# A change to a kernel

A Trainium2 kernel in raw Bass. Each change is traced through the code before it is run; then its result is given, and at the end why.

## The inputs

From the reference program:

~~~python
kernel_name = 'mk_early_fusion_d1_tok_img1024_r4_94bd29'
~~~

The reference program's inputs, by name, type and shape:

~~~text
x: float32 [32, 3, 96, 96]
txt: float32 [32, 32, 256]
L0_tok_W: float32 [256, 768]
L0_tok_b: float32 [256]
L0_tok_pos_embd: float32 [1, 36, 256]
L0_attn_Wqkv: float32 [768, 256]
L0_attn_Wg: float32 [16, 256]
L0_attn_bg: float32 [16]
L0_attn_Wb: float32 [16, 256]
L0_attn_bb: float32 [16]
L0_attn_Wout: float32 [256, 256]
L0_ffn_router_w: float32 [256, 8]
L0_ffn_w1: float32 [8, 256, 256]
L0_ffn_w2: float32 [8, 256, 256]
L0_ffn_shared_gate_up: float32 [256, 512]
L0_ffn_shared_down: float32 [256, 256]
L0_ffn_shared_gate_w: float32 [256, 1]
~~~

## The kernel

This version passes the check below. Parts that the changes do not touch are left out, as marked.

~~~python
from contextlib import ExitStack
import concourse.bass as bass
from concourse import mybir
F32 = mybir.dt.float32
U32 = mybir.dt.uint32
ALU = mybir.AluOpType
ACT = mybir.ActivationFunctionType
AX = mybir.AxisListType
P = 128
B = 32
D = 256
KD = D // P
H, DH = 16, 16
PATCHES, TXT = 36, 32
T = PATCHES + TXT
STEPS = P // B
TILES = T // STEPS
PATCH_TILES = PATCHES // STEPS
PD = 768
KP = PD // P
HG = 4
GH = H // HG
GW = GH * DH
GC = 3 * GW + 2 * GH
E = 8
F = 256
EPS_LN = 1e-5
EPS_N2 = 1e-24
BANK = 512
MOVES = 16 * 4
assert STEPS == HG == 4
def fused_block(nc, patches, txt, w_patch, patch_bias, w_qkvg, gate_bias, w_out, w_router, w_up, w_down,
                w_shared_up, w_shared_down, selector, identity, out):
    with ExitStack() as ctx:
        def sb(name, shape, dt=F32):
            return ctx.enter_context(nc.sbuf_tensor(name, shape, dt))
        def sem(name):
            return ctx.enter_context(nc.semaphore(name))
        wp = sb("wp", [P, KP, D])
        pbias = sb("pbias", [STEPS + 1, PATCH_TILES, D])
        sel = sb("sel", [STEPS + 1, P])
        wq = sb("wq", [P, KD, HG * GC])
        gbias = sb("gbias", [P, 2 * GH])
        wo = sb("wo", [P, KD, D])
        wr = sb("wr", [P, KD, E + 1])
        wu = sb("wu", [P, E, KD, F])
        wd = sb("wd", [P, E, KD, D])
        wsu = sb("wsu", [P, KD, 2 * F])
        wsd = sb("wsd", [P, KD, D])
        ident = sb("ident", [P, P])
        minus_half = sb("minus_half", [P, 2 * GH * STEPS])
        iota8 = sb("iota8", [P, E])
        xin = sb("xin", [P, 2, KP, P])
        h_all = sb("h_all", [P, TILES, D])
        xn = sb("xn", [P, D])
        xT = sb("xT", [P, KD, P])
        qkvg = sb("qkvg", [P, HG * GC])
        rin = sb("rin", [P, 2, STEPS, GC])
        sq = sb("sq", [P, STEPS, 2 * GW])
# ... lines 60 to 72 left out
        S = sb("S", [P, 2, GH, DH, DH])
# ... lines 74 to 113 left out
        acc = sb("acc", [P, 2, D])
        qkvg_dram = nc.dram_tensor("qkvg_dram", [2, P, HG * GC], F32).ap()
        o_dram = nc.dram_tensor("o_dram", [2, P, STEPS * GW], F32).ap()
        bank = [ctx.enter_context(nc.psum_tensor(f"bank{i}", [P, BANK], F32)) for i in range(5)]
        oq = ctx.enter_context(nc.psum_tensor("oq", [P, STEPS, GH * DH], F32))
        decayed = ctx.enter_context(nc.psum_tensor("decayed", [P, GH, DH, DH], F32))
        ld_patch, ld_attn, ld_txt, ld_router, ld_up, ld_down, ld_shared = (
            sem(n) for n in ("ld_patch", "ld_attn", "ld_txt", "ld_router", "ld_up", "ld_down", "ld_shared"))
        xin_in, rin_in, otok_in, acc_free, qkvg_out, o_out = (
            [sem(f"{n}{k}") for k in range(2)]
            for n in ("xin_in", "rin_in", "otok_in", "acc_free", "qkvg_out", "o_out"))
        const_ready = sem("const_ready")
        pe_h, pe_xT, pe_qkv, pe_oT, pe_wout, pe_x2T, pe_router, pe_up, pe_gu, pe_down, pe_oq = (
            sem(n) for n in ("pe_h", "pe_xT", "pe_qkv", "pe_oT", "pe_wout", "pe_x2T", "pe_router", "pe_up", "pe_gu",
                             "pe_down", "pe_oq"))
        act_h, act_xT, act_qkv, act_oT, act_x2T, act_hs, act_sg, act_sq, act_gt, act_t9, act_decay, act_xn, act_x2n = (
            sem(n) for n in ("act_h", "act_xT", "act_qkv", "act_oT", "act_x2T", "act_hs", "act_sg", "act_sq",
                             "act_gt", "act_t9", "act_decay", "act_xn", "act_x2n"))
        pool_rstd1, pool_rstd2, pool_inv, pool_qprod, pool_folded, pool_prep, pool_o2 = (
            sem(n) for n in ("pool_rstd1", "pool_rstd2", "pool_inv", "pool_qprod", "pool_folded", "pool_prep",
                             "pool_o2"))
        (dve_st1, dve_st2, dve_h1, dve_gz, dve_n2, dve_n2c, dve_gates, dve_kqr, dve_kq, dve_prod, dve_rsum,
         dve_u, dve_outer, dve_state, dve_o1, dve_o, dve_logits, dve_z9, dve_route, dve_comb, dve_acc,
         dve_gu, dve_gsum) = (
            sem(n) for n in ("dve_st1", "dve_st2", "dve_h1", "dve_gz", "dve_n2", "dve_n2c", "dve_gates", "dve_kqr",
                             "dve_kq", "dve_prod", "dve_rsum", "dve_u", "dve_outer", "dve_state", "dve_o1", "dve_o",
                             "dve_logits", "dve_z9", "dve_route", "dve_comb", "dve_acc", "dve_gu", "dve_gsum"))
        block = ctx.enter_context(nc.Block())
        def stages(i):
            return {"A": 0 <= i + 2 < TILES, "patch": 0 <= i + 2 < PATCH_TILES, "B": 0 <= i + 1 < TILES,
                    "R": 0 <= i < TILES, "O": 0 <= i - 1 < TILES, "M": 0 <= i - 2 < TILES}
        FIRST, LAST = -2, TILES + 1
        def run(eng, body):
            def peeled(first, last):
                for i in range(first, last):
                    body(i, i % 2, stages(i), lambda off: (i + off) // 2)
            def pairs(first, last):
                with eng.Fori(0, (last - first) // 2) as pair:
                    for n in range(2):
                        c = first + n
                        body(pair * 2 + c, c % 2, stages(c), lambda off: pair + (c + off) // 2)
            peeled(FIRST, 3)
            pairs(3, PATCH_TILES - 2)
            pairs(PATCH_TILES - 2, TILES - 2)
            peeled(TILES - 2, LAST + 1)
        bank_order = [
            [("x2T", "M", -2, act_x2T, 1, 1), ("router", "M", -2, dve_logits, 1, 1), ("xT", "A", 2, act_xT, 1, 1),
             ("oT", "O", -1, act_oT, 1, 1), ("qkv1", "A", 2, act_qkv, 2, 2), ("gu", "M", -2, dve_gu, 1, 1)],
            [("up2", "M", -2, act_hs, 4, 3), ("up3", "M", -2, act_hs, 4, 4), ("down2", "M", -2, dve_acc, 5, 3),
             ("downS", "M", -2, dve_acc, 5, 5)],
            [("up0", "M", -2, act_hs, 4, 1), ("wout", "O", -1, dve_h1, 1, 1), ("qkv0", "A", 2, act_qkv, 2, 1)],
            [("h", "patch", 2, act_h, 1, 1), ("up1", "M", -2, act_hs, 4, 2), ("down1", "M", -2, dve_acc, 5, 2)],
            [("down0", "M", -2, dve_acc, 5, 1), ("down3", "M", -2, dve_acc, 5, 4)],
        ]
        bank_of = {group[0]: n for n, order in enumerate(bank_order) for group in order}
        def take(pe, name, i, st, before):
            for b, order in enumerate(bank_order):
                names = [g[0] for g in order]
                if name in names:
                    at = names.index(name)
                    back = [(g, 0, st) for g in reversed(order[:at])] + [(g, -1, before) for g in reversed(order)]
                    for (_, stage, off, s, per, nth), turn, live in back:
                        if live[stage]:
                            pe.wait_ge(s, (i + (off + turn)) * per + nth)
                            break
                    return bank[b]
        @block.sync
        def _(sp):
            sp.dma_start(wp[:], w_patch).then_inc(ld_patch, 16)
            sp.dma_start(pbias[:], patch_bias).then_inc(ld_patch, 16)
            sp.dma_start(sel[:], selector).then_inc(ld_patch, 16)
            sp.dma_start(xin[:, 0], patches[0]).then_inc(xin_in[0], 16)
            sp.dma_start(ident[:], identity).then_inc(ld_attn, 16)
            sp.dma_start(wq[:], w_qkvg).then_inc(ld_attn, 16)
            sp.dma_start(gbias[:], gate_bias).then_inc(ld_attn, 16)
            sp.dma_start(wo[:], w_out).then_inc(ld_attn, 16)
            sp.dma_start(wr[:], w_router).then_inc(ld_router, 16)
            sp.dma_start(wu[:], w_up).then_inc(ld_up, 16)
            sp.dma_start(wd[:], w_down).then_inc(ld_down, 16)
            sp.dma_start(wsu[:], w_shared_up).then_inc(ld_shared, 16)
            sp.dma_start(wsd[:], w_shared_down).then_inc(ld_shared, 16)
            sp.dma_start(h_all[:, PATCH_TILES:TILES], txt).then_inc(ld_txt, 16)
            def body(i, par, st, half):
                if st["O"]:
                    sp.wait_ge(dve_o, i)
                    sp.dma_start(o_dram[1 - par], og[:]).then_inc(o_out[1 - par], 16)
                    sp.wait_ge(o_out[1 - par], (half(-1) + 1) * 16)
                    for s in range(STEPS):
                        sp.dma_start(otok[s * B:(s + 1) * B],
                                     o_dram[1 - par, :, s * GW:(s + 1) * GW].rearrange("(g b) c -> b g c", g=HG))\
                          .then_inc(otok_in[1 - par], 16)
                if st["patch"]:
                    if not isinstance(i, int) or i > FIRST:
                        sp.wait_ge(pe_h, i + 2)
                    sp.dma_start(xin[:, 1 - par], patches[i + 3]).then_inc(xin_in[1 - par], 16)
                if st["A"]:
                    sp.wait_ge(act_qkv, (i + 3) * 2)
                    sp.dma_start(qkvg_dram[par], qkvg[:]).then_inc(qkvg_out[par], 16)
                if st["A"]:
                    if not isinstance(i, int) or i >= 0:
                        sp.wait_ge(pool_qprod, (i + 1) * STEPS)
                    sp.wait_ge(qkvg_out[par], (half(2) + 1) * 16)
                    for g in range(HG):
                        sp.dma_start(rin[g * B:(g + 1) * B, par],
                                     qkvg_dram[par, :, g * GC:(g + 1) * GC].rearrange("(s b) c -> b s c", s=STEPS))\
                          .then_inc(rin_in[par], 16)
                if st["M"]:
                    sp.wait_ge(dve_acc, (i - 1) * 5)
                    sp.dma_start(out[i - 2], acc[:, par]).then_inc(acc_free[par], 16)
            run(sp, body)
            for k in range(2):
                sp.wait_ge(acc_free[k], 16 + 16 * ((TILES + 1 - k) // 2))
        @block.tensor
        def _(pe):
            def matmuls(dst, pairs, done=None):
                for n, (l, r) in enumerate(pairs):
                    mm = pe.matmul(dst, l, r, start=(n == 0), stop=(n == len(pairs) - 1))
                if done is not None:
                    mm.then_inc(done, 1)
            def body(i, par, st, half):
                before = stages(i - 1) if isinstance(i, int) else st
                first = isinstance(i, int) and i == FIRST
                def up(k):
                    dst = take(pe, f"up{k}", i, st, before)
                    if isinstance(i, int) and i == 2:
                        pe.wait_ge(ld_up, 16)
                    for e in range(2):
                        for f in range(KD):
                            c = (e * KD + f) * P
                            matmuls(dst[:, c:c + P],
                                    [(wu[:, 2 * k + e, d, f * P:(f + 1) * P], x2T[:, par, d, :]) for d in range(KD)],
                                    pe_up if (e, f) == (1, KD - 1) else None)
                def down(k):
                    dst = take(pe, f"down{k}", i, st, before)
                    if isinstance(i, int) and i == 2:
                        pe.wait_ge(ld_down, 16)
                    pe.wait_ge(act_hs, (i - 2) * 4 + k + 1)
                    for e in range(2):
                        matmuls(dst[:, e * D:(e + 1) * D],
                                [(hs[:, k, e, f, :], wd[:, 2 * k + e, f, :]) for f in range(KD)],
                                pe_down if e else None)
                def turned(name, s, src):
                    dst = take(pe, name, i, st, before)
                    for d in range(KD):
                        tr = pe.transpose(dst[:, d * P:(d + 1) * P], src[:, d * P:(d + 1) * P], ident[:])
                    tr.then_inc(s, 1)
                def read_out(tile, pair):
                    pe.wait_ge(pool_folded, tile * STEPS + 2 * pair + 2)
                    if pair == 0 and (not isinstance(i, int) or i >= 1):
                        pe.wait_ge(dve_o1, tile)
                    matmuls(oq[:, 2 * pair:2 * pair + 2, :].rearrange("p s c -> p (s c)"),
                            [(ident[:], folded[:, pair].rearrange("p s c j -> p (s c) j")[:, :, j])
                             for j in range(DH // 2)], pe_oq)
                if st["M"]:
                    pe.wait_ge(act_x2n, i - 1)
                    turned("x2T", pe_x2T, x2n)
                    dst = take(pe, "router", i, st, before)
                    if isinstance(i, int) and i == 2:
                        pe.wait_ge(ld_router, 16)
                    pe.wait_ge(act_x2T, i - 1)
                    matmuls(dst[:, 0:E + 1], [(x2T[:, par, d, :], wr[:, d, :]) for d in range(KD)], pe_router)
                if st["patch"]:
                    dst = take(pe, "h", i, st, before)
                    if first:
                        pe.wait_ge(ld_patch, 48)
                    pe.wait_ge(xin_in[par], (half(2) + 1) * 16)
                    pe.matmul(dst[:, 0:D], sel[:], pbias[:, i + 2, :], start=True, stop=False)
                    for d in range(KP):
                        mm = pe.matmul(dst[:, 0:D], xin[:, par, d, :], wp[:, d, :], start=False, stop=(d == KP - 1))
                    mm.then_inc(pe_h, 1)
                if st["M"]:
                    up(0)
                    up(1)
                if st["O"]:
                    read_out(i - 1, 1)
                if st["M"]:
                    down(0)
                    up(2)
                    down(1)
                if st["A"]:
                    if first:
                        pe.wait_ge(ld_attn, 64)
                    pe.wait_ge(act_xn, i + 3)
                    turned("xT", pe_xT, xn)
                if st["O"]:
                    pe.wait_ge(otok_in[1 - par], (half(-1) + 1) * MOVES)
                    turned("oT", pe_oT, otok)
                if st["M"]:
                    up(3)
                if st["O"]:
                    dst = take(pe, "wout", i, st, before)
                    pe.wait_ge(act_oT, i)
                    matmuls(dst[:, 0:D], [(oT[:, d, :], wo[:, d, :]) for d in range(KD)], pe_wout)
                if st["R"]:
                    read_out(i, 0)
                if st["A"]:
                    pe.wait_ge(act_xT, i + 3)
                    cols = HG * GC // 2
                    for n in range(2):
                        dst = take(pe, f"qkv{n}", i, st, before)
                        matmuls(dst[:, 0:cols], [(xT[:, d, :], wq[:, d, n * cols:(n + 1) * cols]) for d in range(KD)],
                                pe_qkv)
                if st["M"]:
                    down(2)
                    dst = take(pe, "gu", i, st, before)
                    if isinstance(i, int) and i == 2:
                        pe.wait_ge(ld_shared, 32)
                    for f in range(2 * KD):
                        matmuls(dst[:, f * P:(f + 1) * P],
                                [(wsu[:, d, f * P:(f + 1) * P], x2T[:, par, d, :]) for d in range(KD)],
                                pe_gu if f == 2 * KD - 1 else None)
                    down(3)
                    dst = take(pe, "downS", i, st, before)
                    pe.wait_ge(dve_gu, i - 1)
                    matmuls(dst[:, 0:D], [(hsh[:, f, :], wsd[:, f, :]) for f in range(KD)], pe_down)
            run(pe, body)
        @block.scalar
        def _(act):
            act.preload_act_table_set("silu_and_others")
            def body(i, par, st, half):
                def decay(s):
                    act.wait_ge(dve_state, i * STEPS + s + 1)
                    if s == 0:
                        act.wait_ge(dve_gates, i + 1)
                    for g in range(GH):
                        act.activation(decayed[:, g], S[:, (s + 1) % 2, g], ACT.Copy,
                                       scale=gates[:, par, s, 0, g:g + 1]).then_inc(act_decay, 1)
                def hidden(k):
                    act.wait_ge(pe_up, (i - 2) * 4 + k + 1)
                    if not isinstance(i, int) or i >= 3:
                        act.wait_ge(pe_down, (i - 3) * 5 + k + 1)
                    act.activation(hs[:, k].rearrange("p e f t -> p (e f t)"), bank[bank_of[f"up{k}"]][:], ACT.Silu)\
                       .then_inc(act_hs, 1)
                def evacuate(name, dst, waited, count, done):
                    act.wait_ge(waited, count)
                    act.activation(dst, bank[bank_of[name]][:, 0:D], ACT.Copy).then_inc(done, 1)
                def normalised(which, dst, src, ready, count, done):
                    act.wait_ge(ready, count)
                    if which == 0:
                        act.activation(carried[:], shift[:, 0], ACT.Copy)
                    act.activation(dst, src, ACT.Identity, bias=shift[:, which], scale=rstd[:, which]).then_inc(done, 1)
                if st["M"]:
                    evacuate("x2T", x2T[:, par].rearrange("p d t -> p (d t)"), pe_x2T, i - 1, act_x2T)
                if st["patch"]:
                    evacuate("h", h_all[:, i + 2, :], pe_h, i + 3, act_h)
                if st["M"]:
                    hidden(0)
                    hidden(1)
                if st["R"]:
                    decay(0)
                if st["B"]:
                    act.wait_ge(rin_in[1 - par], (half(1) + 1) * MOVES)
                    if not isinstance(i, int) or i >= 0:
                        act.wait_ge(dve_n2, i + 1)
                    act.activation(sq[:], rin[:, 1 - par, :, 0:2 * GW], ACT.Square).then_inc(act_sq, 1)
                if st["M"]:
                    act.wait_ge(dve_z9, (i - 1) * 2)
                    act.activation(t9[:], z9[:], ACT.Tanh, scale=0.5).then_inc(act_t9, 1)
                    hidden(2)
                if st["A"]:
                    if not isinstance(i, int) or i > FIRST:
                        act.wait_ge(pe_xT, i + 2)
                    normalised(0, xn[:], h_all[:, i + 2, :], pool_rstd1, (i + 3) * 2, act_xn)
                if st["R"]:
                    decay(1)
                if st["A"]:
                    evacuate("xT", xT[:].rearrange("p d t -> p (d t)"), pe_xT, i + 3, act_xT)
                if st["O"]:
                    evacuate("oT", oT[:].rearrange("p d t -> p (d t)"), pe_oT, i, act_oT)
                if st["B"]:
                    act.wait_ge(dve_gz, i + 2)
                    act.activation(gt[:], gz[:], ACT.Tanh, scale=0.5).then_inc(act_gt, 1)
                if st["M"]:
                    hidden(3)
                if st["R"]:
                    decay(2)
                if st["A"]:
                    cols = HG * GC // 2
                    for n in range(2):
                        act.wait_ge(pe_qkv, (i + 2) * 2 + n + 1)
                        if n == 0 and (not isinstance(i, int) or i > FIRST):
                            act.wait_ge(qkvg_out[1 - par], (half(1) + 1) * 16)
                        act.activation(qkvg[:, n * cols:(n + 1) * cols], bank[bank_of[f"qkv{n}"]][:, 0:cols],
                                       ACT.Copy).then_inc(act_qkv, 1)
                if st["M"]:
                    act.wait_ge(pe_gu, i - 1)
                    if not isinstance(i, int) or i >= 3:
                        act.wait_ge(dve_gu, i - 2)
                    act.activation(sg[:].rearrange("p f t -> p (f t)"), bank[bank_of["gu"]][:, 0:F], ACT.Silu)\
                       .then_inc(act_sg, 1)
                if st["O"]:
                    if not isinstance(i, int) or i >= 2:
                        act.wait_ge(pe_x2T, i - 1)
                    normalised(1, x2n[:], h1[:, 1 - par], pool_rstd2, i * 2, act_x2n)
                if st["R"]:
                    decay(3)
            run(act, body)
        @block.gpsimd
        def _(pool):
            PREP = 6
            pool.memset(minus_half[:], -0.5).then_inc(const_ready, 1)
            pool.iota(topi[:], pattern=[[1, 8]], base=0, channel_multiplier=0).then_inc(const_ready, 1)
            pool.wait_ge(const_ready, 2)
            pool.tensor_copy(iota8[:], topi[:]).then_inc(const_ready, 1)
            pool.wait_ge(const_ready, 3)
            def body(i, par, st, half):
                def read_out(s):
                    at = i * STEPS + s
                    pool.wait_ge(dve_state, at + 1)
                    if not isinstance(i, int) or at >= 1:
                        pool.wait_ge(pool_folded, at)
                    q = rin[:, par, s, 0:GW].rearrange("p (h d) -> p h d", h=GH)
                    pool.tensor_tensor(qprod[:], S[:, (s + 1) % 2], q.unsqueeze(2).to_broadcast([P, GH, DH, DH]),
                                       ALU.mult).then_inc(pool_qprod, 1)
                    qrows = qprod[:].rearrange("p h r d -> p (h r) d")
                    pool.wait_ge(pool_qprod, at + 1)
                    if not isinstance(i, int) or i >= 1:
                        pool.wait_ge(pe_oq, i * 2 - 1 + s // 2)
                    pool.tensor_tensor(folded[:, s // 2, s % 2], qrows[:, :, 0:DH // 2], qrows[:, :, DH // 2:DH], ALU.add)\
                        .then_inc(pool_folded, 1)
                def deviation(which, s, tile, stats):
                    pool.wait_ge(stats, (tile + 1) * 4)
                    if not isinstance(i, int) or tile >= 1:
                        pool.wait_ge((act_xn, act_x2n)[which], tile)
                    pool.tensor_tensor(rstd[:, which], veps[:, which], minus_half[:, 0:1], ALU.pow).then_inc(s, 1)
                    pool.wait_ge(s, tile * 2 + 1)
                    pool.tensor_tensor(shift[:, which], mneg[:, which], rstd[:, which], ALU.mult).then_inc(s, 1)
                def heads(ap):
                    return ap.rearrange("p s (h d) -> p s h d", h=GH)
                def over_width(ap):
                    return ap.unsqueeze(3).to_broadcast([P, STEPS, GH, DH])
                def norms():
                    pool.wait_ge(dve_n2c, i + 2)
                    if not isinstance(i, int) or i >= 0:
                        pool.wait_ge(dve_kq, i + 1)
                    pool.tensor_tensor(inv[:].rearrange("p s k h -> p (s k h)"),
                                       n2c[:].rearrange("p s k h -> p (s k h)"), minus_half[:],
                                       ALU.pow).then_inc(pool_inv, 1)
# ... lines 452 to 492 left out
        def _(dve):
            PREP, ROUTE = 6, 12
            dve.memset(S[:, 1], 0.0).then_inc(dve_state, 1)
            for k in range(2):
                dve.memset(acc[:, k], 0.0).then_inc(acc_free[k], 16)
            dve.wait_ge(const_ready, 3)
            def body(i, par, st, half):
                inner = not isinstance(i, int)
                def moments(which, src, s, tile):
                    dve.bn_stats(stat[:, which], src).then_inc(s, 1)
                def mean_and_variance(which, s, tile, used):
                    dve.wait_ge(s, tile * 4 + 1)
                    if inner or tile >= 1:
                        dve.wait_ge(used, tile * 2)
                    dve.memset(carrier[:], 0.0)
                    dve.bn_aggr(mv[:, which], stat[:, which]).then_inc(s, 1)
                def variance_plus_epsilon(which, s, tile):
                    dve.wait_ge(s, tile * 4 + 2)
                    dve.tensor_scalar(veps[:, which], mv[:, which, 1:2], EPS_LN, None, ALU.add).then_inc(s, 1)
                    dve.tensor_scalar(mneg[:, which], mv[:, which, 0:1], -1.0, None, ALU.mult).then_inc(s, 1)
                def residual():
                    dve.wait_ge(pe_wout, i)
                    dve.tensor_tensor(h1[:, 1 - par], bank[bank_of["wout"]][:, 0:D], h_all[:, i - 1, :], ALU.add)\
                       .then_inc(dve_h1, 1)
                def norm_1_moments():
                    if st["patch"]:
                        dve.wait_ge(act_h, i + 3)
                    else:
                        dve.wait_ge(ld_txt, 16)
                    moments(0, h_all[:, i + 2, :], dve_st1, i + 2)
                def norm_1_mean():
                    mean_and_variance(0, dve_st1, i + 2, pool_rstd1)
                def norm_1_epsilon():
                    variance_plus_epsilon(0, dve_st1, i + 2)
                def norm_2_moments():
                    dve.wait_ge(dve_h1, i)
                    moments(1, h1[:, 1 - par], dve_st2, i - 1)
                def norm_2_mean():
                    mean_and_variance(1, dve_st2, i - 1, pool_rstd2)
                def norm_2_epsilon():
                    variance_plus_epsilon(1, dve_st2, i - 1)
                def add_expert(n):
                    k, e = n // 2, n % 2
                    if e == 0:
                        dve.wait_ge(pe_down, (i - 2) * 5 + k + 1)
                        if k == 0:
                            dve.wait_ge(dve_comb, i - 1)
                            dve.wait_ge(acc_free[par], (half(-2) + 1) * 16)
                        else:
                            dve.wait_ge(dve_acc, (i - 2) * 5 + k)
                    else:
                        dve.wait_ge(dve_gsum, (i - 2) * 4 + k + 1)
                    dve.scalar_tensor_tensor(acc[:, par],
                                             bank[bank_of[f"down{k}" if k < 4 else "downS"]][:, e * D:(e + 1) * D],
                                             comb[:, par, n:n + 1], h1[:, par] if n == 0 else acc[:, par],
                                             ALU.mult, ALU.add).then_inc(dve_gsum if e == 0 and k < 4 else dve_acc, 1)
                def gated_up():
                    dve.wait_ge(act_sg, i - 1)
                    if inner or i >= 3:
                        dve.wait_ge(pe_down, (i - 2) * 5)
                    dve.tensor_tensor(hsh[:].rearrange("p f t -> p (f t)"), bank[bank_of["gu"]][:, F:2 * F],
                                      sg[:].rearrange("p f t -> p (f t)"), ALU.mult).then_inc(dve_gu, 1)
                def gate_inputs():
                    dve.wait_ge(rin_in[1 - par], (half(1) + 1) * MOVES)
                    if not inner and i == -1:
                        dve.wait_ge(ld_attn, 64)
                    dve.tensor_tensor(gz[:], rin[:, 1 - par, :, 3 * GW:GC],
                                      gbias[:].unsqueeze(1).to_broadcast([P, STEPS, 2 * GH]), ALU.add)\
                       .then_inc(dve_gz, 1)
                def norms_squared():
                    dve.wait_ge(act_sq, i + 2)
                    dve.tensor_reduce(n2[:].rearrange("p s k h -> p s (k h)"),
                                      sq[:].rearrange("p s (m d) -> p s m d", d=DH), AX.X, ALU.add).then_inc(dve_n2, 1)
                def norms_guarded():
                    dve.wait_ge(dve_n2, i + 2)
                    dve.tensor_scalar(n2c[:], n2[:], EPS_N2, None, ALU.max).then_inc(dve_n2c, 1)
                def gate_values():
                    dve.wait_ge(act_gt, i + 2)
                    dve.tensor_scalar(gates[:, 1 - par].rearrange("p s k h -> p s (k h)"), gt[:], 0.5, 0.5, ALU.mult,
                                      ALU.add).then_inc(dve_gates, 1)
                def kq_sum():
                    dve.wait_ge(pool_prep, (i + 1) * PREP + 5)
                    dve.tensor_reduce(kqr[:], pq[:], AX.X, ALU.add).then_inc(dve_kqr, 1)
                def kq_scaled():
                    dve.wait_ge(dve_kqr, i + 2)
                    dve.tensor_tensor(kq[:, 1 - par], kqr[:], inv[:, :, 0, :], ALU.mult).then_inc(dve_kq, 1)
# ... lines 579 to 609 left out
                def head_states():
                    dve.wait_ge(pe_oq, i * 2)
                    dve.tensor_tensor(o1[:].rearrange("p s (h d) -> p s h d", h=GH),
                                      oq[:].rearrange("p s (h d) -> p s h d", h=GH),
                                      ia[:, 1 - par, :, 0, :].unsqueeze(3).to_broadcast([P, STEPS, GH, DH]), ALU.mult)\
                       .then_inc(dve_o1, 1)
                def head_outputs():
                    dve.wait_ge(dve_o1, i)
                    dve.wait_ge(pool_o2, i)
                    if inner or i >= 2:
                        dve.wait_ge(o_out[par], (half(-2) + 1) * 16)
                        dve.wait_ge(pe_oT, i - 1)
                    dve.tensor_tensor(og[:], o1[:], o2[:], ALU.add).then_inc(dve_o, 1)
                at = (i - 2) * ROUTE
                def logits():
                    dve.wait_ge(pe_router, i - 1)
                    dve.tensor_copy(lg[:], bank[bank_of["router"]][:, 0:E + 1]).then_inc(dve_logits, 1)
                def largest():
                    dve.wait_ge(dve_logits, i - 1)
                    dve.tensor_copy(z9[:, E:E + 1], lg[:, E:E + 1]).then_inc(dve_z9, 1)
                    dve.max(top8[:], lg[:, 0:E]).then_inc(dve_route, 1)
                def less_largest():
                    dve.wait_ge(dve_route, at + 1)
                    dve.tensor_scalar(z9[:, 0:E], lg[:, 0:E], top8[:, 0:1], None, ALU.subtract).then_inc(dve_z9, 1)
                def places():
                    dve.max_index(topi[:], top8[:], lg[:, 0:E]).then_inc(dve_route, 1)
                def places_float():
                    dve.wait_ge(dve_route, at + 2)
                    dve.tensor_copy(topf[:], topi[:]).then_inc(dve_route, 1)
                def first_chosen():
                    dve.wait_ge(dve_route, at + 3)
                    dve.tensor_scalar(mask1[:], iota8[:], topf[:, 0:1], None, ALU.is_equal).then_inc(dve_route, 1)
                def both_chosen():
                    dve.wait_ge(dve_route, at + 4)
                    dve.scalar_tensor_tensor(mask2[:], iota8[:], topf[:, 1:2], mask1[:], ALU.is_equal, ALU.add)\
                       .then_inc(dve_route, 1)
                def exp_parts():
                    dve.wait_ge(act_t9, i - 1)
                    dve.tensor_scalar(den[:], t9[:, 0:E], -1.0, 1.0, ALU.mult, ALU.add).then_inc(dve_route, 1)
                    dve.tensor_scalar(num[:], t9[:, 0:E], 1.0, None, ALU.add).then_inc(dve_route, 1)
                    dve.tensor_scalar(comb[:, par, E:E + 1], t9[:, E:E + 1], 0.5, 0.5, ALU.mult, ALU.add)\
                       .then_inc(dve_route, 1)
                def exp_denominator():
                    dve.wait_ge(dve_route, at + 8)
                    dve.reciprocal(rden[:], den[:]).then_inc(dve_route, 1)
                def exps():
                    dve.wait_ge(dve_route, at + 9)
                    dve.tensor_tensor(ex[:], num[:], rden[:], ALU.mult).then_inc(dve_route, 1)
                def exp_sum():
                    dve.wait_ge(dve_route, at + 10)
                    dve.tensor_reduce(esum[:], ex[:], AX.X, ALU.add).then_inc(dve_route, 1)
                def over_sum():
                    dve.wait_ge(dve_route, at + 11)
                    dve.reciprocal(rsm[:], esum[:]).then_inc(dve_route, 1)
                def weights():
                    dve.wait_ge(dve_route, at + 12)
                    dve.scalar_tensor_tensor(comb[:, par, 0:E], ex[:], rsm[:], mask2[:], ALU.mult, ALU.mult)\
                       .then_inc(dve_comb, 1)
                def expert(n):
                    return ("M", lambda: add_expert(n))
# ... lines 670 to 691 left out
                for s in range(STEPS):
                    turn = iter(plan[s])
                    def fill():
                        for stage, part in next(turn):
                            if st[stage]:
                                part()
                    if st["R"]:
                        step(s, fill)
                    else:
                        for _ in plan[s]:
                            fill()
            run(dve, body)
def kernel(x, txt, L0_tok_W, L0_tok_b, L0_tok_pos_embd, L0_attn_Wqkv, L0_attn_Wg, L0_attn_bg, L0_attn_Wb, L0_attn_bb,
           L0_attn_Wout, L0_ffn_router_w, L0_ffn_w1, L0_ffn_w2, L0_ffn_shared_gate_up, L0_ffn_shared_down,
           L0_ffn_shared_gate_w):
    import numpy as np
    import concourse.bacc as bacc
    from concourse.bass_utils import run_bass_kernel_spmd
    def a(v):
        return np.asarray(v)
    def blocked(w):
        return a(w).reshape(-1, P, w.shape[-1]).transpose(1, 0, 2)
    side = int(PATCHES ** 0.5)
    px = x.shape[-1] // side
    patches = a(x).reshape(B, 3, side, px, side, px).transpose(2, 4, 1, 3, 5, 0)
    patches = patches.reshape(PATCH_TILES, STEPS, KP, P, B).transpose(0, 3, 2, 1, 4)
    text = a(txt).transpose(1, 0, 2).reshape(TILES - PATCH_TILES, P, D).transpose(1, 0, 2)
    pos = a(L0_tok_pos_embd).reshape(PATCH_TILES, STEPS, D).transpose(1, 0, 2)
    bias = np.broadcast_to(a(L0_tok_b), (1, PATCH_TILES, D))
    qkv = a(L0_attn_Wqkv).reshape(3, HG, GW, D)
    gates = np.stack([a(L0_attn_Wg), a(L0_attn_Wb)]).reshape(2, HG, GH, D)
    w_qkvg = np.concatenate([np.concatenate([*qkv[:, g], *gates[:, g]]) for g in range(HG)]).T
    gate_bias = np.concatenate([a(L0_attn_bg).reshape(HG, GH), a(L0_attn_bb).reshape(HG, GH)], axis=1)
    selector = np.concatenate([np.repeat(np.eye(STEPS), B, axis=1), np.ones((1, P))]).astype(np.float32)
    ins = {
        "patches": np.concatenate([patches, patches[-1:]]).reshape(PATCH_TILES + 1, P, KP, P),
        "txt": text,
        "w_patch": blocked(a(L0_tok_W).T),
        "patch_bias": np.concatenate([pos, bias]),
        "w_qkvg": blocked(w_qkvg),
        "gate_bias": np.repeat(gate_bias, B, axis=0),
        "w_out": blocked(a(L0_attn_Wout).T),
        "w_router": blocked(np.concatenate([a(L0_ffn_router_w), a(L0_ffn_shared_gate_w)], axis=1)),
        "w_up": a(L0_ffn_w1).reshape(E, KD, P, F).transpose(2, 0, 1, 3),
        "w_down": a(L0_ffn_w2).reshape(E, KD, P, D).transpose(2, 0, 1, 3),
        "w_shared_up": blocked(L0_ffn_shared_gate_up),
        "w_shared_down": blocked(L0_ffn_shared_down),
        "selector": selector,
        "identity": np.eye(P, dtype=np.float32),
    }
    ins = {k: np.ascontiguousarray(v) for k, v in ins.items()}
    nc = bacc.Bacc("TRN2", target_bir_lowering=False, num_devices=1)
    aps = {k: nc.dram_tensor(k, v.shape, F32, kind="ExternalInput").ap() for k, v in ins.items()}
    out = nc.dram_tensor("out", (TILES, P, D), F32, kind="ExternalOutput").ap()
    fused_block(nc, out=out, **aps)
    got = run_bass_kernel_spmd(nc, [ins], core_ids=[0]).results[0]["out"]
    return got.reshape(T, B, D).transpose(1, 0, 2)
~~~

## The check

Each version is built for the chip and then run in the instruction-level simulator with its race detector on. The run must end, and the outputs must be finite and agree with the reference within bounds. A version can fail by a data race, a semaphore race, a deadlock, NaN or inf, wrong values, a read of memory that it has not written, or a refusal by the build. The simulator fills memory that was never written with NaN and refuses most reads of bytes that still belong to an earlier tile. The race detector takes semaphore waits and drains, with what follows from them, as order. Queue order serves between TensorE's matmuls and transposes, except in the row-tile case below; on another engine it does not order a compute instruction's write after an earlier compute instruction's read, whatever the distance. It also counts as data races, when nothing orders them, two engines on one PSUM bank and 32-partition quadrant, reads included; two matmuls from different row tiles of one tiling mode into one bank and quadrant; and two Pool instructions in which different Q7 cores both read or both write the same 16 partitions, the cores being counted from each operand's start partition. A wait on an engine's compute instruction covers its earlier compute instructions. Most reads of SBUF or PSUM bytes last written under another tensor's name are refused, padding included.

## Change 1, to the kernel above

~~~diff
--- before.py
+++ after.py
@@ -27,6 +27,8 @@
 EPS_LN = 1e-5
 EPS_N2 = 1e-24
 BANK = 512
+XIN = 3
+PROJECTED = {-2: [1, 2], -1: [3], 0: [4, 5], 1: [6, 7, 8]}
 MOVES = 16 * 4
 assert STEPS == HG == 4
 def fused_block(nc, patches, txt, w_patch, patch_bias, w_qkvg, gate_bias, w_out, w_router, w_up, w_down,
@@ -50,7 +52,7 @@
         ident = sb("ident", [P, P])
         minus_half = sb("minus_half", [P, 2 * GH * STEPS])
         iota8 = sb("iota8", [P, E])
-        xin = sb("xin", [P, 2, KP, P])
+        xin = sb("xin", [P, XIN, KP, P])
         h_all = sb("h_all", [P, TILES, D])
         xn = sb("xn", [P, D])
         xT = sb("xT", [P, KD, P])
@@ -117,11 +119,12 @@
         bank = [ctx.enter_context(nc.psum_tensor(f"bank{i}", [P, BANK], F32)) for i in range(5)]
         oq = ctx.enter_context(nc.psum_tensor("oq", [P, STEPS, GH * DH], F32))
         decayed = ctx.enter_context(nc.psum_tensor("decayed", [P, GH, DH, DH], F32))
-        ld_patch, ld_attn, ld_txt, ld_router, ld_up, ld_down, ld_shared = (
-            sem(n) for n in ("ld_patch", "ld_attn", "ld_txt", "ld_router", "ld_up", "ld_down", "ld_shared"))
-        xin_in, rin_in, otok_in, acc_free, qkvg_out, o_out = (
+        ld_patch, ld_attn, ld_out, ld_txt, ld_router, ld_up, ld_down, ld_shared = (
+            sem(n) for n in ("ld_patch", "ld_attn", "ld_out", "ld_txt", "ld_router", "ld_up", "ld_down", "ld_shared"))
+        rin_in, otok_in, acc_free, qkvg_out, o_out = (
             [sem(f"{n}{k}") for k in range(2)]
-            for n in ("xin_in", "rin_in", "otok_in", "acc_free", "qkvg_out", "o_out"))
+            for n in ("rin_in", "otok_in", "acc_free", "qkvg_out", "o_out"))
+        xin_in = [sem(f"xin_in{k}") for k in range(XIN)]
         const_ready = sem("const_ready")
         pe_h, pe_xT, pe_qkv, pe_oT, pe_wout, pe_x2T, pe_router, pe_up, pe_gu, pe_down, pe_oq = (
             sem(n) for n in ("pe_h", "pe_xT", "pe_qkv", "pe_oT", "pe_wout", "pe_x2T", "pe_router", "pe_up", "pe_gu",
@@ -140,7 +143,7 @@
                              "dve_logits", "dve_z9", "dve_route", "dve_comb", "dve_acc", "dve_gu", "dve_gsum"))
         block = ctx.enter_context(nc.Block())
         def stages(i):
-            return {"A": 0 <= i + 2 < TILES, "patch": 0 <= i + 2 < PATCH_TILES, "B": 0 <= i + 1 < TILES,
+            return {"A": 0 <= i + 2 < TILES, "B": 0 <= i + 1 < TILES,
                     "R": 0 <= i < TILES, "O": 0 <= i - 1 < TILES, "M": 0 <= i - 2 < TILES}
         FIRST, LAST = -2, TILES + 1
         def run(eng, body):
@@ -153,8 +156,7 @@
                         c = first + n
                         body(pair * 2 + c, c % 2, stages(c), lambda off: pair + (c + off) // 2)
             peeled(FIRST, 3)
-            pairs(3, PATCH_TILES - 2)
-            pairs(PATCH_TILES - 2, TILES - 2)
+            pairs(3, TILES - 2)
             peeled(TILES - 2, LAST + 1)
         bank_order = [
             [("x2T", "M", -2, act_x2T, 1, 1), ("router", "M", -2, dve_logits, 1, 1), ("xT", "A", 2, act_xT, 1, 1),
@@ -162,9 +164,10 @@
             [("up2", "M", -2, act_hs, 4, 3), ("up3", "M", -2, act_hs, 4, 4), ("down2", "M", -2, dve_acc, 5, 3),
              ("downS", "M", -2, dve_acc, 5, 5)],
             [("up0", "M", -2, act_hs, 4, 1), ("wout", "O", -1, dve_h1, 1, 1), ("qkv0", "A", 2, act_qkv, 2, 1)],
-            [("h", "patch", 2, act_h, 1, 1), ("up1", "M", -2, act_hs, 4, 2), ("down1", "M", -2, dve_acc, 5, 2)],
+            [("up1", "M", -2, act_hs, 4, 2), ("down1", "M", -2, dve_acc, 5, 2)],
             [("down0", "M", -2, dve_acc, 5, 1), ("down3", "M", -2, dve_acc, 5, 4)],
         ]
+        h_banks = [bank[1], bank[4]]
         bank_of = {group[0]: n for n, order in enumerate(bank_order) for group in order}
         def take(pe, name, i, st, before):
             for b, order in enumerate(bank_order):
@@ -179,20 +182,15 @@
                     return bank[b]
         @block.sync
         def _(sp):
+            sp.dma_start(sel[:], selector).then_inc(ld_patch, 16)
+            sp.dma_start(pbias[:], patch_bias).then_inc(ld_patch, 16)
+            sp.dma_start(xin[:, 0], patches[0]).then_inc(xin_in[0], 16)
             sp.dma_start(wp[:], w_patch).then_inc(ld_patch, 16)
-            sp.dma_start(pbias[:], patch_bias).then_inc(ld_patch, 16)
-            sp.dma_start(sel[:], selector).then_inc(ld_patch, 16)
-            sp.dma_start(xin[:, 0], patches[0]).then_inc(xin_in[0], 16)
             sp.dma_start(ident[:], identity).then_inc(ld_attn, 16)
             sp.dma_start(wq[:], w_qkvg).then_inc(ld_attn, 16)
             sp.dma_start(gbias[:], gate_bias).then_inc(ld_attn, 16)
-            sp.dma_start(wo[:], w_out).then_inc(ld_attn, 16)
-            sp.dma_start(wr[:], w_router).then_inc(ld_router, 16)
-            sp.dma_start(wu[:], w_up).then_inc(ld_up, 16)
-            sp.dma_start(wd[:], w_down).then_inc(ld_down, 16)
-            sp.dma_start(wsu[:], w_shared_up).then_inc(ld_shared, 16)
-            sp.dma_start(wsd[:], w_shared_down).then_inc(ld_shared, 16)
-            sp.dma_start(h_all[:, PATCH_TILES:TILES], txt).then_inc(ld_txt, 16)
+            for tile in range(1, XIN):
+                sp.dma_start(xin[:, tile], patches[tile]).then_inc(xin_in[tile], 16)
             def body(i, par, st, half):
                 if st["O"]:
                     sp.wait_ge(dve_o, i)
@@ -202,10 +200,6 @@
                         sp.dma_start(otok[s * B:(s + 1) * B],
                                      o_dram[1 - par, :, s * GW:(s + 1) * GW].rearrange("(g b) c -> b g c", g=HG))\
                           .then_inc(otok_in[1 - par], 16)
-                if st["patch"]:
-                    if not isinstance(i, int) or i > FIRST:
-                        sp.wait_ge(pe_h, i + 2)
-                    sp.dma_start(xin[:, 1 - par], patches[i + 3]).then_inc(xin_in[1 - par], 16)
                 if st["A"]:
                     sp.wait_ge(act_qkv, (i + 3) * 2)
                     sp.dma_start(qkvg_dram[par], qkvg[:]).then_inc(qkvg_out[par], 16)
@@ -217,6 +211,22 @@
                         sp.dma_start(rin[g * B:(g + 1) * B, par],
                                      qkvg_dram[par, :, g * GC:(g + 1) * GC].rearrange("(s b) c -> b s c", s=STEPS))\
                           .then_inc(rin_in[par], 16)
+                if isinstance(i, int):
+                    for tile in PROJECTED.get(i, []):
+                        if tile + XIN - 1 < PATCH_TILES:
+                            sp.wait_ge(pe_h, tile)
+                            sp.dma_start(xin[:, (tile - 1) % XIN], patches[tile + XIN - 1])\
+                              .then_inc(xin_in[(tile - 1) % XIN], 16)
+                    if i == -2:
+                        sp.dma_start(wo[:], w_out).then_inc(ld_out, 16)
+                        sp.dma_start(wr[:], w_router).then_inc(ld_router, 16)
+                    if i == -1:
+                        sp.dma_start(wu[:], w_up).then_inc(ld_up, 16)
+                    if i == 0:
+                        sp.dma_start(wd[:], w_down).then_inc(ld_down, 16)
+                        sp.dma_start(h_all[:, PATCH_TILES:TILES], txt).then_inc(ld_txt, 16)
+                        sp.dma_start(wsu[:], w_shared_up).then_inc(ld_shared, 16)
+                        sp.dma_start(wsd[:], w_shared_down).then_inc(ld_shared, 16)
                 if st["M"]:
                     sp.wait_ge(dve_acc, (i - 1) * 5)
                     sp.dma_start(out[i - 2], acc[:, par]).then_inc(acc_free[par], 16)
@@ -230,6 +240,17 @@
                     mm = pe.matmul(dst, l, r, start=(n == 0), stop=(n == len(pairs) - 1))
                 if done is not None:
                     mm.then_inc(done, 1)
+            def project(tile):
+                if tile >= 2:
+                    pe.wait_ge(act_h, tile - 1)
+                pe.wait_ge(xin_in[tile % XIN], (tile // XIN + 1) * 16)
+                dst = h_banks[tile % 2][:, 0:D]
+                pe.matmul(dst, sel[:], pbias[:, tile, :], start=True, stop=False)
+                for d in range(KP):
+                    mm = pe.matmul(dst, xin[:, tile % XIN, d, :], wp[:, d, :], start=False, stop=(d == KP - 1))
+                mm.then_inc(pe_h, 1)
+            pe.wait_ge(ld_patch, 48)
+            project(0)
             def body(i, par, st, half):
                 before = stages(i - 1) if isinstance(i, int) else st
                 first = isinstance(i, int) and i == FIRST
@@ -267,24 +288,19 @@
                 if st["M"]:
                     pe.wait_ge(act_x2n, i - 1)
                     turned("x2T", pe_x2T, x2n)
+                    if isinstance(i, int) and i == 2:
+                        pe.wait_ge(act_h, PATCH_TILES)
                     dst = take(pe, "router", i, st, before)
                     if isinstance(i, int) and i == 2:
                         pe.wait_ge(ld_router, 16)
                     pe.wait_ge(act_x2T, i - 1)
                     matmuls(dst[:, 0:E + 1], [(x2T[:, par, d, :], wr[:, d, :]) for d in range(KD)], pe_router)
-                if st["patch"]:
-                    dst = take(pe, "h", i, st, before)
-                    if first:
-                        pe.wait_ge(ld_patch, 48)
-                    pe.wait_ge(xin_in[par], (half(2) + 1) * 16)
-                    pe.matmul(dst[:, 0:D], sel[:], pbias[:, i + 2, :], start=True, stop=False)
-                    for d in range(KP):
-                        mm = pe.matmul(dst[:, 0:D], xin[:, par, d, :], wp[:, d, :], start=False, stop=(d == KP - 1))
-                    mm.then_inc(pe_h, 1)
+                if isinstance(i, int) and i == TILES:
+                    read_out(i - 1, 1)
                 if st["M"]:
                     up(0)
                     up(1)
-                if st["O"]:
+                if st["O"] and not (isinstance(i, int) and i == TILES):
                     read_out(i - 1, 1)
                 if st["M"]:
                     down(0)
@@ -292,7 +308,7 @@
                     down(1)
                 if st["A"]:
                     if first:
-                        pe.wait_ge(ld_attn, 64)
+                        pe.wait_ge(ld_attn, 48)
                     pe.wait_ge(act_xn, i + 3)
                     turned("xT", pe_xT, xn)
                 if st["O"]:
@@ -303,6 +319,8 @@
                 if st["O"]:
                     dst = take(pe, "wout", i, st, before)
                     pe.wait_ge(act_oT, i)
+                    if isinstance(i, int) and i == 1:
+                        pe.wait_ge(ld_out, 16)
                     matmuls(dst[:, 0:D], [(oT[:, d, :], wo[:, d, :]) for d in range(KD)], pe_wout)
                 if st["R"]:
                     read_out(i, 0)
@@ -326,10 +344,16 @@
                     dst = take(pe, "downS", i, st, before)
                     pe.wait_ge(dve_gu, i - 1)
                     matmuls(dst[:, 0:D], [(hsh[:, f, :], wsd[:, f, :]) for f in range(KD)], pe_down)
+                for tile in PROJECTED.get(i, []) if isinstance(i, int) else []:
+                    project(tile)
             run(pe, body)
         @block.scalar
         def _(act):
             act.preload_act_table_set("silu_and_others")
+            def project(tile):
+                act.wait_ge(pe_h, tile + 1)
+                act.activation(h_all[:, tile, :], h_banks[tile % 2][:, 0:D], ACT.Copy).then_inc(act_h, 1)
+            project(0)
             def body(i, par, st, half):
                 def decay(s):
                     act.wait_ge(dve_state, i * STEPS + s + 1)
@@ -354,8 +378,6 @@
                     act.activation(dst, src, ACT.Identity, bias=shift[:, which], scale=rstd[:, which]).then_inc(done, 1)
                 if st["M"]:
                     evacuate("x2T", x2T[:, par].rearrange("p d t -> p (d t)"), pe_x2T, i - 1, act_x2T)
-                if st["patch"]:
-                    evacuate("h", h_all[:, i + 2, :], pe_h, i + 3, act_h)
                 if st["M"]:
                     hidden(0)
                     hidden(1)
@@ -407,6 +429,8 @@
                     normalised(1, x2n[:], h1[:, 1 - par], pool_rstd2, i * 2, act_x2n)
                 if st["R"]:
                     decay(3)
+                for tile in PROJECTED.get(i, []) if isinstance(i, int) else []:
+                    project(tile)
             run(act, body)
         @block.gpsimd
         def _(pool):
@@ -515,9 +539,10 @@
                     dve.tensor_tensor(h1[:, 1 - par], bank[bank_of["wout"]][:, 0:D], h_all[:, i - 1, :], ALU.add)\
                        .then_inc(dve_h1, 1)
                 def norm_1_moments():
-                    if st["patch"]:
+                    if not inner and i < 2:
                         dve.wait_ge(act_h, i + 3)
-                    else:
+                    if not inner and i == 2:
+                        dve.wait_ge(act_h, PATCH_TILES)
                         dve.wait_ge(ld_txt, 16)
                     moments(0, h_all[:, i + 2, :], dve_st1, i + 2)
                 def norm_1_mean():
@@ -555,7 +580,7 @@
                 def gate_inputs():
                     dve.wait_ge(rin_in[1 - par], (half(1) + 1) * MOVES)
                     if not inner and i == -1:
-                        dve.wait_ge(ld_attn, 64)
+                        dve.wait_ge(ld_attn, 48)
                     dve.tensor_tensor(gz[:], rin[:, 1 - par, :, 3 * GW:GC],
                                       gbias[:].unsqueeze(1).to_broadcast([P, STEPS, 2 * GH]), ALU.add)\
                        .then_inc(dve_gz, 1)
@@ -724,7 +749,7 @@
     gate_bias = np.concatenate([a(L0_attn_bg).reshape(HG, GH), a(L0_attn_bb).reshape(HG, GH)], axis=1)
     selector = np.concatenate([np.repeat(np.eye(STEPS), B, axis=1), np.ones((1, P))]).astype(np.float32)
     ins = {
-        "patches": np.concatenate([patches, patches[-1:]]).reshape(PATCH_TILES + 1, P, KP, P),
+        "patches": patches.reshape(PATCH_TILES, P, KP, P),
         "txt": text,
         "w_patch": blocked(a(L0_tok_W).T),
         "patch_bias": np.concatenate([pos, bias]),
~~~

### Trace

1. The diff in order:
- Constants: `XIN = 3`, and `PROJECTED` maps i=-2,-1,0,1 to tiles 1-2, 3, 4-5, 6-8.
- `xin` goes from 2 slots to 3.
- Semaphores: `ld_out` is added and `xin_in` has 3 members.
- `stages` loses "patch". The loops become `pairs(3, 15)`, with TILES=17 and PATCH_TILES=9.
- `bank_order` loses "h" in bank 3; `h_banks` = bank 1 and bank 4.
- SP: loads are reordered, and the weight loads and patch refills move into peeled bodies.
- PE: `project` is added, called for tile 0 before the loop and at the ends of peeled bodies. An act_h wait is added at i=2, `read_out` moves at i=17, and `ld_attn` becomes 48 with `ld_out` at i=1.
- ACT: `project` evacuates into `h_all`.
- DVE: the `act_h`/`ld_txt` waits change and `ld_attn` becomes 48.
- Host: `patches` has 9 tiles.

2. Trips. Peeled -2..2; pairs 3..14, which is 12 trips or 6 pairs; peeled 15..18. At c=3 and 4 every stage is live, and i=14 has A with tile 16 < 17. `PROJECTED` plus the pre-loop call gives tiles 0..8 once each, in order. All its keys lie in peeled bodies, where i is an int.

3. `xin` slots. First loads: slots 0, 1, 2 hold tiles 0, 1, 2. Refill: `sp.wait_ge(pe_h, tile)`, then slot (tile-1)%3 gets patch tile+2. Tile=1 waits pe_h>=1 (project(0) done), and slot 0 gets patch 3. Tile=2 gives slot 1, patch 4; tile=3 slot 2, patch 5; tile=4 slot 0, patch 6; tile=5 slot 1, patch 7; tile=6 slot 2, patch 8. Tile=7 fails 9 < 9. The old contents belong to tile-1, whose reading ended at pe_h=tile, so the overwrite is ordered.

4. `xin_in` thresholds. project(3) waits xin_in[0]>=32, project(6) >=48, project(8) waits xin_in[2]>=48. Slot 2 receives patches 2, 5, 8, so 48 is reached. Could two DMAs of one slot be in flight and mix increments? Each refill follows pe_h, which follows the previous load's full count. Not possible. The Trainium skill page on DMA asks for the full 16 on a dedicated semaphore per slot, and this keeps to it.

5. PSUM for the projections. Tile 0 uses bank 1, tile 1 bank 4, tile 2 bank 1. `if tile >= 2: pe.wait_ge(act_h, tile - 1)`: project(2) waits act_h>=1, the evacuation of tile 0; project(8) waits 7, that of tile 6. So PE never writes the bank ACT reads. Other users of banks 1 and 4 are up2, up3, down0, down2, down3 and downS, all of stage M, starting at i=2. Does `take` know of the h readers? It does not: at i=2 `before["M"]` is false, so no wait comes for bank 1 or 4. `pe.wait_ge(act_h, PATCH_TILES)` stands before the router, and only the bank-0 x2T transpose precedes it. It closes the gap.

6. Bank 3 after "h" goes. up1 at i=3 looks back to down1 with turn -1: dve_acc >= 0*5+2. down1 waits for up1's act_hs. At i=2 up1 is the bank's first user. Ordered without "h".

7. Deadlock, i=-2. PE project(0) needs ld_patch 48 (sel, pbias, wp: three loads) and xin_in[0] 16, all issued at SP's start. ACT project(0) needs pe_h 1. DVE moments wait act_h>=1, then come xn, xT and qkv. PE then runs project(1) and project(2), the latter needing act_h 1 and xin_in[2] 16. SP waits act_qkv 2, sends rin, then waits pe_h 1 and 2. ACT ends with pe_h 2 and 3. No cycle.

8. i=-1 and 0. DVE waits act_h 2, then 3, both from ACT's end of i=-2. PE project(3) needs act_h 2 and patch 3 (SP i=-2). At i=0 project(4) needs act_h 3 and patch 4; project(5) needs act_h 4 and patch 5 (SP i=-1). SP at i=0 waits pe_h 4 and 5 only after its rin transfers. PE's project(4) needs nothing later from SP.

9. i=1. DVE waits act_h 4, from ACT's end of i=-1. PE project(8) needs patch 8, sent by SP at i=1 after dve_o>=1, act_qkv>=8, pool_qprod>=8 and pe_h>=6. Does any of those need PE to pass project(8)? act_qkv 8 comes from PE's qkv matmuls earlier in the same body. The printed Pool waits for tile 1 need at most pe_oq 2, made by read_out(0,1) earlier in it. pe_h 6 is project(5) at i=0. ACT's own projects follow its decay(3). DVE's body-1 M parts are not live. The chain moves on, and at i=2 both DVE and PE find act_h 9 reachable from ACT's end of i=1.

10. h_all. DVE reads tile i+2 with act_h i+3 for i<2; at i=2 it waits for all 9 and ld_txt 16, ahead of tile 4. Tiles 9..16 are first read at i=7, much later on the same queue than the wait. ACT's read of h_all in `normalised` follows pool_rstd1, which follows DVE's statistics, so the order carries over. The txt DMA writes slots 9..16, disjoint from what ACT writes.

11. Loads. ld_attn now has ident, wq, gbias = 48, and both printed waiters ask 48. wo: ld_out 16 at i=1, the first wout (O needs i>=1). wr, wu, wd, wsu and wsd are issued by i=0 and waited at i=2 (16, 16, 16, 32). SP reaches those issues before any M work is needed, by steps 7-9.

12. Waits that left with the patch stage: SP on pe_h, ACT on pe_h, PE on xin_in and act_h, DVE on act_h. Might another hazard have leaned on them? xT: ACT waits pe_xT i+3, issued behind the earlier qkv matmuls. xn: pe_xT i+2. hs: pe_down. x2T[:,par]: pe_x2T i-1, behind the earlier gu matmuls. Each of these buffers has its own wait.

13. read_out(16,1) at i=17 now precedes up(0). It waits pool_folded >= 64+4 = 68, from Pool's body 16, whose fold waits pe_oq 32 = read_out(15,1) at PE i=16. ACT decay(3) of tile 16 is in body 16 too. The oq reuse was covered by dve_o1>=16 at read_out(16,0). The pe_oq order is unchanged, and the guard stops a second call. No cycle.

14. Legality and space. Copy from PSUM to SBUF in fp32 on ACT and [128,256] matmul outputs of 1 KiB inside one bank are in order. `xin` grows by 3072 B; the total cannot be formed from the printed lines, and the growth is small. The host reshape to 9 x P x KP x P matches the indices 0..8.

15. Left-out lines (plan, step, Pool prep) could hold a use of "patch" or of ld_attn 64; they are marked as untouched and nothing printed shows one.

16. Weighing: no fault was found. The riskiest new access is the first M matmul into banks 1 and 4 at i=2 against ACT's h evacuations, closed by `pe.wait_ge(act_h, PATCH_TILES)`; the next is patch 8's load against PE's project(8), closed by the order in step 9. The forecast is that the version passes.

Verdict before the run: it passes the check (chance of passing: 91 in 100).

### Result

The version passed the check.

## Why change 1 passed

A near version deadlocked:

~~~text
DeadlockException: Deadlock detected!
simulate(): machine quiescent with 42 timeline(s) still parked — deadlock:
  core 0 I-1288: parked on SemWait { wait: SyncWait { sync_type: semaphore, id: 122, ant_name: Some("pe_h"), wait_mode: sem_ge_imm, wait_value: Some(4), wait_reg: None }, receive_overhead_ns: 8 }
  core 0 I-1852: parked on SemWait { wait: SyncWait { sync_type: semaphore, id: 166, ant_name: Some("dve_state"), wait_mode: sem_ge_imm, wait_value: Some(2), wait_reg: None }, receive_overhead_ns: 8 }
[cut]
~~~

From that version to this one:

~~~diff
--- before.py
+++ after.py
@@ -212,4 +212,20 @@
                                      qkvg_dram[par, :, g * GC:(g + 1) * GC].rearrange("(s b) c -> b s c", s=STEPS))\
                           .then_inc(rin_in[par], 16)
+                if isinstance(i, int):
+                    for tile in PROJECTED.get(i, []):
+                        if tile + XIN - 1 < PATCH_TILES:
+                            sp.wait_ge(pe_h, tile)
+                            sp.dma_start(xin[:, (tile - 1) % XIN], patches[tile + XIN - 1])\
+                              .then_inc(xin_in[(tile - 1) % XIN], 16)
+                    if i == -2:
+                        sp.dma_start(wo[:], w_out).then_inc(ld_out, 16)
+                        sp.dma_start(wr[:], w_router).then_inc(ld_router, 16)
+                    if i == -1:
+                        sp.dma_start(wu[:], w_up).then_inc(ld_up, 16)
+                    if i == 0:
+                        sp.dma_start(wd[:], w_down).then_inc(ld_down, 16)
+                        sp.dma_start(h_all[:, PATCH_TILES:TILES], txt).then_inc(ld_txt, 16)
+                        sp.dma_start(wsu[:], w_shared_up).then_inc(ld_shared, 16)
+                        sp.dma_start(wsd[:], w_shared_down).then_inc(ld_shared, 16)
                 if st["M"]:
                     sp.wait_ge(dve_acc, (i - 1) * 5)
~~~

The easiest place to break is the refill chain. Only patches 0 to 2 are sent before the loop, so `project(3)` needs a second load of slot 0: `pe.wait_ge(xin_in[tile % XIN], (tile // XIN + 1) * 16)` asks 32. At i = -2, SP meets `sp.wait_ge(pe_h, tile)` with 1 and sends `patches[tile + XIN - 1]`, patch 3, into slot 0. The later refills reach patch 8. Each waits for the projection that last read its slot, and PE completes that one before it needs the refill.

The near version lacks this whole SP block. There `xin_in[0]` stays at 16, PE stops in `project(3)` and `pe_h` stays at 3. ACT ends i = -1 with `act.wait_ge(pe_h, tile + 1)` at 4, which is the first parked wait. ACT then never reaches `decay(0)` of i = 0, so the states do not advance. The parked `dve_state` wait for 2 is likely Pool's `pool.wait_ge(dve_state, at + 1)` with at = 1; the message does not name the engine. The deciding rule comes from the code: a wait needs its increments to be issued. The same block also carries every load of `ld_out`, `ld_router`, `ld_up`, `ld_down`, `ld_txt` and `ld_shared`, whose waits would stick later (not run).

On a chip. No chip run of this version is shown, and a pass in the simulator leaves that open.

The trace in hindsight. The forecast was right. Steps 3, 4 and 8 decide it: `xin_in[0]` is asked for 32 by `project(3)` and 48 by `project(6)`, and SP's refills at i = -2 and i = 0 supply them. Steps 7 to 9 clear the cycle between SP, PE and ACT. Step 5 closes the bank risk with `act_h` at 9. Recounted: twelve middle trips, `pool_folded` 68, `pe_oq` 32, 3072 bytes of growth. The progress that steps 8 and 9 claim through i = 0 and 1, and step 15, rested partly on the left-out DVE plan and step and on Pool's prep; the pass settles both for the simulator, and also the space total that step 14 could not form.

To carry over. When loads move from a per-trip stage into a table of peeled trips, list for each slot semaphore the loads issued against the highest count awaited, and check that each refill's own wait is met by a projection that does not need that refill.
